# Weight residency and streaming: all second-layer matrices kept in SBUF, all first-layer matrices streamed through five narrower slots, with matching hidden block widths

A Trainium2 kernel in raw Bass, reviewed for correctness before it was run.

## The reference

~~~python
import numpy as np
import jax
import jax.numpy as jnp
def _softmax(x, axis=-1):
    return jax.nn.softmax(x, axis=axis)
def _gelu(x):
    return jax.nn.gelu(x, approximate=True)
def _silu(x):
    return jax.nn.silu(x)
def _sigmoid(x):
    return jax.nn.sigmoid(x)
def _layernorm(x, axis=-1, eps=1e-05):
    m = jnp.mean(x, axis=axis, keepdims=True)
    v = jnp.var(x, axis=axis, keepdims=True)
    return (x - m) / jnp.sqrt(v + eps)
def _scatter_add(tgt, idx, src, axis=0):
    return tgt.at[idx].add(src)
def _segment_sum(src, seg, n):
    return jax.ops.segment_sum(src, seg, n)
kernel_name = 'mk_rec_standalone_d1_rec_r8_13c186'
def setup_inputs(seed: int=0):
    np.random.seed(seed)
    _w = jnp.asarray
    def _rec_inputs():
        import jax
        import jax.numpy as jnp
        _rk = jax.random.key(seed)
        r_x = jax.random.randint(jax.random.fold_in(_rk, 1), (512, 26, 8), 0, 125000, jnp.int32)
        return r_x
    r_x = _rec_inputs()
    def _L0_rec_setup():
        import jax, jax.numpy as jnp
        import numpy as np
        V = 125000
        D = 64
        F = 26
        L = 8
        B = 512
        IN_DIM = F * D
        HIDDENS = (1024, 1024, 512)
        key = jax.random.key(seed)
        ks = jax.random.split(key, 4 + 4 * len(HIDDENS))
        inp = {}
        inp['x'] = jax.random.randint(ks[0], (B, F, L), 0, V, dtype=jnp.int64)
        inp['emb_table'] = jax.random.normal(ks[1], (V, D), dtype=jnp.float32) * 0.01
        ki = 2
        for i, h in enumerate(HIDDENS):
            inp[f'w1_{i}'] = jax.random.normal(ks[ki], (IN_DIM, h), dtype=jnp.float32) * 0.02
            inp[f'b1_{i}'] = jnp.zeros((h,), dtype=jnp.float32)
            inp[f'w2_{i}'] = jax.random.normal(ks[ki + 1], (h, IN_DIM), dtype=jnp.float32) * 0.02
            inp[f'b2_{i}'] = jnp.zeros((IN_DIM,), dtype=jnp.float32)
            ki += 2
        inp['lin_w'] = jax.random.normal(ks[ki], (IN_DIM, 1), dtype=jnp.float32) * 0.02
        inp['lin_b'] = jnp.zeros((1,), dtype=jnp.float32)
        return inp
    _L0_rec_all = _L0_rec_setup()
    _L0_rec_in = {k: v for k, v in _L0_rec_all.items() if k in ('emb_table', 'w1_0', 'b1_0', 'w2_0', 'b2_0', 'w1_1', 'b1_1', 'w2_1', 'b2_1', 'w1_2', 'b1_2', 'w2_2', 'b2_2', 'lin_w', 'lin_b')}
    del _L0_rec_all
    return {'r_x': r_x, 'L0_rec_emb_table': _L0_rec_in['emb_table'], 'L0_rec_w1_0': _L0_rec_in['w1_0'], 'L0_rec_b1_0': _L0_rec_in['b1_0'], 'L0_rec_w2_0': _L0_rec_in['w2_0'], 'L0_rec_b2_0': _L0_rec_in['b2_0'], 'L0_rec_w1_1': _L0_rec_in['w1_1'], 'L0_rec_b1_1': _L0_rec_in['b1_1'], 'L0_rec_w2_1': _L0_rec_in['w2_1'], 'L0_rec_b2_1': _L0_rec_in['b2_1'], 'L0_rec_w1_2': _L0_rec_in['w1_2'], 'L0_rec_b1_2': _L0_rec_in['b1_2'], 'L0_rec_w2_2': _L0_rec_in['w2_2'], 'L0_rec_b2_2': _L0_rec_in['b2_2'], 'L0_rec_lin_w': _L0_rec_in['lin_w'], 'L0_rec_lin_b': _L0_rec_in['lin_b']}
def reference(r_x, L0_rec_emb_table, L0_rec_w1_0, L0_rec_b1_0, L0_rec_w2_0, L0_rec_b2_0, L0_rec_w1_1, L0_rec_b1_1, L0_rec_w2_1, L0_rec_b2_1, L0_rec_w1_2, L0_rec_b1_2, L0_rec_w2_2, L0_rec_b2_2, L0_rec_lin_w, L0_rec_lin_b):
    import jax
    import jax.numpy as jnp
    def _L0_rec_ref(x, emb_table, w1_0, b1_0, w2_0, b2_0, w1_1, b1_1, w2_1, b2_1, w1_2, b1_2, w2_2, b2_2, lin_w, lin_b):
        import jax, jax.numpy as jnp
        import numpy as np
        V = 125000
        D = 64
        F = 26
        L = 8
        B = 512
        IN_DIM = F * D
        HIDDENS = (1024, 1024, 512)
        pooled = emb_table[x].sum(axis=2)
        feat = pooled.reshape(x.shape[0], -1)
        for w1, b1, w2, b2 in ((w1_0, b1_0, w2_0, b2_0), (w1_1, b1_1, w2_1, b2_1), (w1_2, b1_2, w2_2, b2_2)):
            h = jax.nn.relu(feat @ w1 + b1)
            feat = jax.nn.relu(h @ w2 + b2 + feat)
        return jax.nn.sigmoid(feat @ lin_w + lin_b)
    y = _L0_rec_ref(r_x, L0_rec_emb_table, L0_rec_w1_0, L0_rec_b1_0, L0_rec_w2_0, L0_rec_b2_0, L0_rec_w1_1, L0_rec_b1_1, L0_rec_w2_1, L0_rec_b2_1, L0_rec_w1_2, L0_rec_b1_2, L0_rec_w2_2, L0_rec_b2_2, L0_rec_lin_w, L0_rec_lin_b)
    return y
_drawn_inputs = setup_inputs
def setup_inputs(seed=0):
    import zlib
    import numpy as np
    out = dict(_drawn_inputs(seed))
    spreads = {'L0_rec_b1_0': (0.0, 0.8),
     'L0_rec_b2_0': (0.0, 0.429),
     'L0_rec_b1_1': (0.0, 0.8),
     'L0_rec_b2_1': (0.0, 0.8),
     'L0_rec_b1_2': (0.0, 2.0),
     'L0_rec_b2_2': (0.0, 2.0)}
    factors = {'L0_rec_emb_table': 8.0,
     'L0_rec_w1_0': 8.0,
     'L0_rec_w2_0': 8.0,
     'L0_rec_w1_1': 8.0,
     'L0_rec_w1_2': 6.874,
     'L0_rec_w2_2': 3.453}
    for name, (base, spread) in spreads.items():
        noise = np.random.default_rng([zlib.crc32(name.encode()), seed]).standard_normal(out[name].shape)
        drawn = base * np.exp(spread * noise) if base else spread * noise
        out[name] = jnp.asarray(drawn.astype(out[name].dtype))
    for name, factor in factors.items():
        out[name] = (out[name] * factor).astype(out[name].dtype)
    return out
~~~

## The kernel before

This version passed the check below.

~~~python
from contextlib import ExitStack
import concourse.bass as bass
from concourse import mybir
F32 = mybir.dt.float32
I32 = mybir.dt.int32
ALU = mybir.AluOpType
ACT = mybir.ActivationFunctionType
AX = mybir.AxisListType
P = 128
BATCH, FIELDS, LOOKUPS, DIM = 512, 26, 8, 64
IN_DIM = FIELDS * DIM
HIDDENS = (1024, 1024, 512)
FC = IN_DIM // P
FPC = P // DIM
HC = [h // P for h in HIDDENS]
QUADS = 4
QCHUNKS = FC // QUADS
REST = P // QUADS
QUAD = QCHUNKS * P + REST
LOOP_TILES = 2
TILES = [128, 128, 128, 64, 64]
FULL = TILES.count(P)
REDUCED_AFTER = [[1, 1, 1, 1, 1, 1], [1, 1, 1, 1, 1, 1], [2, 2, 3, 2, 1, 1], [1, 1, 1, 1, 1, 1], [0] * 6]
BAG_UNITS = [[4, 4, 4, 1]] * FULL + [[7, 6], [4, 3, 2, 2, 1, 1]]
DMAS = FPC * LOOKUPS
ROUNDS = FULL + 1
ROW_BUFS = 5
PAIRS = [(k, min(k + 2, FC)) for k in range(0, FC, 2)]
AHEAD = 2
SLABS = FC + HC[0] + FC
SLOTS = 7
BANKWISE = 4
IDENT, HALVES, CONSTS = 0, P, P + P // 2
B1 = [0, HC[0], HC[0] + HC[1]]
B2 = [sum(HC) + FC * n for n in range(3)]
LIN_W = sum(HC) + 3 * FC
PARAMS = LIN_W + FC
class Tile:
    def __init__(self, i):
        self.m = TILES[i]
        self.side = P // self.m
        self.f_blocks = QUADS // self.side
        self.f_units = self.f_blocks + 1
        self.bag_units = BAG_UNITS[i]
        self.reduced_after = REDUCED_AFTER[i]
        self.last = i == len(TILES) - 1
    def h_width(self, n):
        return min(512, HIDDENS[n] // self.side // 2)
    def h_blocks(self, n):
        return HIDDENS[n] // self.side // self.h_width(n)
    def h_order(self, n):
        per, blocks = self.h_width(n) // P, self.h_blocks(n)
        return [((j * blocks + s) * per + i, s) for s in range(blocks) for j in range(self.side) for i in range(per)]
    def f_order(self):
        out = [(QCHUNKS * (j * self.f_blocks + s) + i, s)
               for s in range(self.f_blocks) for j in range(self.side) for i in range(QCHUNKS)]
        return out + [(FC - 1, self.f_blocks)]
    def bag_order(self):
        return [(k, u) for u, n in enumerate(self.bag_units) for k in range(sum(self.bag_units[:u]), sum(self.bag_units[:u]) + n)]
    def units_before(self, n, features=False):
        return sum(self.h_blocks(i) + self.f_units for i in range(n)) + (self.h_blocks(n) if features else 0)
    def banks_before(self, n, features=False):
        return sum(self.h_blocks(i) + self.f_blocks for i in range(n)) + (self.h_blocks(n) if features else 0)
    def slabs(self):
        return ([(("w1", 0), k) for k in range(FC)] + [(("w2", 0), k) for k, _ in self.h_order(0)]
                + [(("w1", 1), k) for k, _ in self.f_order()])
def slot_loads(slot):
    return len(range(slot, SLABS, SLOTS))
def buf_units(buf):
    return len(range(buf, FC, ROW_BUFS))
class Base:
    def __init__(self, index, tile_number):
        self.index = index
        self.tile = Tile(tile_number)
        if tile_number < FULL:
            first = Tile(0)
            self.units = index * first.units_before(3)
            self.banks = index * first.banks_before(3)
            self.batches = index * first.m
            self.bag_units = index * len(first.bag_units)
        else:
            before = [Tile(i) for i in range(tile_number)]
            self.units = sum(x.units_before(3) for x in before)
            self.banks = sum(x.banks_before(3) for x in before)
            self.batches = sum(x.m for x in before)
            self.bag_units = sum(len(x.bag_units) for x in before)
def over_tiles(eng, body):
    with eng.Fori(0, LOOP_TILES) as t:
        body(Base(t, 0))
    for t in range(LOOP_TILES, len(TILES)):
        body(Base(t, t))
def of_block(ap, tile, per, blocks, s):
    return ap.rearrange("p (j s i) b -> p s i j b", j=tile.side, s=blocks, i=per)[:, s]
def by_side(ap, tile, per):
    return ap[:, 0:per * P].rearrange("p (i j b) -> p i j b", i=per, j=tile.side)
def recommender(nc, idx_d, table_d, consts_d, params_d, lin_b_d, w1_d, w2_d, out_d):
    with ExitStack() as ctx:
        def sb(name, shape, dt=F32):
            return ctx.enter_context(nc.sbuf_tensor(name, shape, dt))
        def sem(name):
            return ctx.enter_context(nc.semaphore(name))
        idx_all = sb("idx_all", [P, ROUNDS * FC * DMAS], I32)
        idx_now = sb("idx_now", [P, FC * DMAS], I32)
        rows = [sb(f"rows{i}", [P, DMAS * DIM]) for i in range(ROW_BUFS)]
        bags = sb("bags", [P, FC, P])
        feat = sb("feat", [P, FC, P])
        hidden = sb("hidden", [P, max(HC), P])
        by_batch = sb("by_batch", [P, QUADS * QUAD])
        summed = [sb(f"summed{i}", [P, 512]) for i in range(2)]
        consts = sb("consts", [P, CONSTS])
        params = sb("params", [P, PARAMS])
        lin_b = sb("lin_b", [1, 1])
        y = sb("y", [1, BATCH])
        slots = [sb(f"slot{i}", [P, IN_DIM]) for i in range(SLOTS)]
        kept = {("w2", 1): sb("kept_w2_1", [P, HC[1], IN_DIM]),
                ("w1", 2): sb("kept_w1_2", [P, FC, HIDDENS[2]]),
                ("w2", 2): sb("kept_w2_2", [P, HC[2], IN_DIM])}
        ident = consts[:, IDENT:IDENT + P]
        halves = consts[:, HALVES:HALVES + P // 2]
        def bank(name):
            return ctx.enter_context(nc.psum_tensor(name, [P, 512], F32))
        acc = [bank(f"acc{i}") for i in range(QUADS)]
        turned = [bank(f"turned{i}") for i in range(2)]
        lin_ps = bank("lin_ps")
        idx_in = sem("idx_in")
        small_in = sem("small_in")
        kept_in = {("w2", 1): sem("kept_w2_1_in"), ("w1", 2): sem("kept_w1_2_in"), ("w2", 2): sem("kept_w2_2_in")}
        slot_in = [sem(f"slot_in{i}") for i in range(SLOTS)]
        slabs_used = sem("slabs_used")
        idx_copied = sem("idx_copied")
        rows_in = [sem(f"rows_in{i}") for i in range(ROW_BUFS)]
        rows_added = sem("rows_added")
        bags_ready = sem("bags_ready")
        bags_turned = sem("bags_turned")
        bags_copied = sem("bags_copied")
        bank_done = sem("bank_done")
        bank_copied = sem("bank_copied")
        unit_turned = sem("unit_turned")
        unit_added = sem("unit_added")
        unit_ready = sem("unit_ready")
        residual_ready = sem("residual_ready")
        lin_done = sem("lin_done")
        y_ready = sem("y_ready")
        stored = sem("stored")
        block = ctx.enter_context(nc.Block())
        @block.sync
        def _(sp):
            sp.dma_start(idx_all[:, :], idx_d).then_inc(idx_in, 16)
            sp.dma_start(consts[:, :], consts_d).then_inc(small_in, 16)
            sp.dma_start(params[:, :], params_d).then_inc(small_in, 16)
            sp.dma_start(lin_b[:, :], lin_b_d).then_inc(small_in, 16)
            def load(tile, i):
                (kind, n), k = tile.slabs()[i]
                source = (w1_d if kind == "w1" else w2_d)[n][k * P:(k + 1) * P, :]
                sp.dma_start(slots[i % SLOTS][:, 0:source.shape[1]], source).then_inc(slot_in[i % SLOTS], 16)
            for i in range(SLOTS):
                load(Tile(0), i)
            def body(base):
                for i in range(SLOTS, SLABS):
                    sp.wait_ge(slabs_used, base.index * SLABS + i - SLOTS + 1)
                    load(base.tile, i)
                if not base.tile.last:
                    for i in range(SLOTS):
                        sp.wait_ge(slabs_used, base.index * SLABS + max(range(i, SLABS, SLOTS)) + 1)
                        load(base.tile, i)
            over_tiles(sp, body)
            sp.wait_ge(y_ready, len(TILES))
            sp.dma_start(out_d, y[:, :]).then_inc(stored, 16)
            sp.wait_ge(stored, 16)
        @block.gpsimd
        def _(pool):
            def copy_indices(round_, pair):
                begin, end = (k * DMAS for k in PAIRS[pair])
                nc.gpsimd.tensor_copy(idx_now[:, begin:end],
                                      idx_all[:, bass.ds(round_ * (FC * DMAS) + begin, end - begin)],
                                      ).then_inc(idx_copied, 1)
            def gather(round_, pair, units_added, last=False):
                begin, end = PAIRS[pair]
                pool.wait_ge(idx_copied, round_ * len(PAIRS) + pair + 1)
                if units_added is not None:
                    pool.wait_ge(rows_added, units_added)
                if not last:
                    if pair + 1 < len(PAIRS):
                        copy_indices(round_, pair + 1)
                    else:
                        copy_indices(round_ + 1, 0)
                for k in range(begin, end):
                    for g in range(DMAS):
                        nc.gpsimd.indirect_dma_start(
                            rows[k % ROW_BUFS][:, g * DIM:(g + 1) * DIM], None, table_d,
                            bass.IndirectOffsetOnAxis(ap=idx_now[:, k * DMAS + g:k * DMAS + g + 1], axis=0),
                        ).then_inc(rows_in[k % ROW_BUFS], 16)
            def rest_of_round(round_, last=False):
                for pair in range(AHEAD, len(PAIRS)):
                    gather(round_, pair, round_ * FC + PAIRS[pair][1] - ROW_BUFS, last and pair == len(PAIRS) - 1)
            pool.wait_ge(idx_in, 16)
            copy_indices(0, 0)
            for pair in range(AHEAD):
                gather(0, pair, None)
            with pool.Fori(0, ROUNDS - 1) as round_:
                rest_of_round(round_)
                for pair in range(AHEAD):
                    held = max(u for k in range(*PAIRS[pair]) for u in range(k, FC, ROW_BUFS))
                    gather(round_ + 1, pair, round_ * FC + held + 1)
            rest_of_round(ROUNDS - 1, last=True)
        @block.vector
        def _(dve):
            def add_rows(index, k, tile):
                if tile.side == 1:
                    round_, unit, part, parts = index, k, 0, 1
                else:
                    round_, (unit, part), parts = FULL, divmod((index - FULL) * FC + k, 2), 2
                buf, size = unit % ROW_BUFS, DMAS * DIM // parts
                dve.wait_ge(rows_in[buf], round_ * (16 * DMAS * buf_units(buf)) + 16 * DMAS * (unit // ROW_BUFS + 1))
                reduce = nc.vector.tensor_reduce(
                    bags[:, k, :].rearrange("p (f d) -> p f d", f=FPC),
                    rows[buf][:, part * size:(part + 1) * size].rearrange("p (f l d) -> p f d l", f=FPC, d=DIM),
                    AX.X, ALU.add).then_inc(bags_ready, 1)
                if part == parts - 1:
                    dve.wait_ge(bags_ready, index * FC + k + 1)
                    dve.sem_inc(rows_added, 1)
            def add(unit, u, out, turned_ap, other):
                dve.wait_ge(unit_turned, unit + 1)
                if u >= 2:
                    dve.wait_ge(unit_ready, unit - 1)
                nc.vector.tensor_tensor(out, turned_ap, other, ALU.add).then_inc(unit_added, 1)
            def body(base):
                tile, m = base.tile, base.tile.m
                after = Tile(base.index + 1) if isinstance(base.index, int) and not tile.last else Tile(0)
                for k in range(early(base), FC):
                    add_rows(base.index, k, tile)
                done = 0
                for n in range(3):
                    blocks, per = tile.h_blocks(n), tile.h_width(n) // P
                    bias = params[:, B1[n]:B1[n] + HC[n]].unsqueeze(2).to_broadcast([P, HC[n], m])
                    for s in range(blocks):
                        u = tile.units_before(n) + s
                        add(base.units + u, u, by_side(summed[u % 2], tile, per), by_side(turned[u % 2], tile, per),
                            of_block(bias, tile, per, blocks, s))
                    dve.wait_ge(bank_done, base.banks + tile.banks_before(n, True))
                    nc.vector.tensor_tensor(feat[:, :, 0:m], feat[:, :, 0:m],
                                            params[:, B2[n]:B2[n] + FC].unsqueeze(2).to_broadcast([P, FC, m]),
                                            ALU.add).then_inc(residual_ready, 1)
                    for _ in range(tile.reduced_after[2 * n]):
                        add_rows(base.index + 1, done, after)
                        done += 1
                    dve.wait_ge(residual_ready, base.index * 3 + n + 1)
                    for s in range(tile.f_blocks):
                        u = tile.units_before(n, True) + s
                        add(base.units + u, u, by_side(summed[u % 2], tile, QCHUNKS),
                            by_side(turned[u % 2], tile, QCHUNKS),
                            of_block(feat[:, 0:FC - 1, 0:m], tile, QCHUNKS, tile.f_blocks, s))
                    u = tile.units_before(n, True) + tile.f_blocks
                    add(base.units + u, u, summed[u % 2][:, 0:m], turned[u % 2][:, 0:m], feat[:, FC - 1, 0:m])
                    for _ in range(tile.reduced_after[2 * n + 1]):
                        add_rows(base.index + 1, done, after)
                        done += 1
            def early(base):
                if not isinstance(base.index, int):
                    return sum(REDUCED_AFTER[0])
                return sum(REDUCED_AFTER[base.index - 1])
            dve.wait_ge(small_in, 48)
            for k in range(sum(REDUCED_AFTER[0])):
                add_rows(0, k, Tile(0))
            over_tiles(dve, body)
        @block.scalar
        def _(act):
            for matrix in kept:
                kind, n = matrix
                source = (w1_d if kind == "w1" else w2_d)[n]
                act.dma_start(kept[matrix][:, :, :], source.rearrange("(k p) n -> p k n", p=P)).then_inc(kept_in[matrix], 16)
            def copy_bags(base, u):
                tile, m = base.tile, base.tile.m
                begin = sum(tile.bag_units[:u])
                count = tile.bag_units[u]
                act.wait_ge(bags_turned, base.bag_units + u + 1)
                nc.scalar.activation(feat[:, begin:begin + count, 0:m],
                                     turned[u % 2][:, 0:count * m].rearrange("p (k b) -> p k b", k=count),
                                     ACT.Copy).then_inc(bags_copied, 1)
            def copy_bank(bank_index, s, width):
                act.wait_ge(bank_done, bank_index + 1)
                nc.scalar.activation(by_batch[:, s * width:(s + 1) * width], acc[s][:, 0:width],
                                     ACT.Copy).then_inc(bank_copied, 1)
            def rectify(unit, out, source):
                act.wait_ge(unit_added, unit + 1)
                nc.scalar.activation(out, source, ACT.Relu).then_inc(unit_ready, 1)
            def layer(base, first_bank, first_unit, blocks, per, width, target):
                tile = base.tile
                for s in range(blocks + 1):
                    if s < blocks:
                        copy_bank(base.banks + first_bank + s, s, width)
                    if s:
                        u = first_unit + s - 1
                        rectify(base.units + u, of_block(target, tile, per, blocks, s - 1),
                                by_side(summed[u % 2], tile, per))
            def body(base):
                tile, m = base.tile, base.tile.m
                for u in range(len(tile.bag_units)):
                    copy_bags(base, u)
                for n in range(3):
                    layer(base, tile.banks_before(n), tile.units_before(n), tile.h_blocks(n), tile.h_width(n) // P,
                          tile.h_width(n), hidden[:, 0:HC[n], 0:m])
                    layer(base, tile.banks_before(n, True), tile.units_before(n, True), tile.f_blocks, QCHUNKS, QUAD,
                          feat[:, 0:FC - 1, 0:m])
                    u = tile.units_before(n, True) + tile.f_blocks
                    rectify(base.units + u, feat[:, FC - 1, 0:m], summed[u % 2][:, 0:m])
                act.wait_ge(lin_done, base.index + 1)
                nc.scalar.activation(y[0:1, bass.ds(base.batches, m)], lin_ps[0:1, 0:m], ACT.Sigmoid,
                                     bias=lin_b[0:1, 0:1]).then_inc(y_ready, 1)
            over_tiles(act, body)
        @block.tensor
        def _(pe):
            def turn_bags(base, u):
                tile, m = base.tile, base.tile.m
                begin = sum(tile.bag_units[:u])
                count = tile.bag_units[u]
                pe.wait_ge(bags_ready, base.index * FC + begin + count)
                if u >= 2:
                    pe.wait_ge(bags_copied, base.bag_units + u - 1)
                for i in range(count):
                    out, bag = turned[u % 2][:, i * m:(i + 1) * m], bags[:, begin + i, :]
                    if tile.side == 1:
                        last = nc.tensor.transpose(out, bag, ident)
                    else:
                        last = nc.tensor.matmul(out, bag, halves, start=True, stop=True)
                last.then_inc(bags_turned, 1)
            def turn(base, u, bank_index, s, width, per, after_slab=False):
                pe.wait_ge(bank_copied, bank_index + 1)
                if u >= 2:
                    pe.wait_ge(unit_added, base.units + u - 1)
                for i in range(per):
                    last = nc.tensor.transpose(turned[u % 2][:, i * P:(i + 1) * P],
                                               by_batch[:, s * width + i * P:s * width + (i + 1) * P], ident)
                    if i == 0 and after_slab:
                        last.then_inc(slabs_used, 1)
                last.then_inc(unit_turned, 1)
            def turn_rest(base, n):
                tile, m = base.tile, base.tile.m
                u = tile.units_before(n, True) + tile.f_blocks
                pe.wait_ge(unit_added, base.units + u - 1)
                for j in range(tile.side):
                    for s in range(tile.f_blocks):
                        q, rest = j * tile.f_blocks + s, s * QUAD + QCHUNKS * P
                        last = nc.tensor.matmul(turned[u % 2][q * REST:(q + 1) * REST, 0:m],
                                                by_batch[:, rest:rest + REST], ident[:, j * m:(j + 1) * m],
                                                start=True, stop=True)
                last.then_inc(unit_turned, 1)
            def product(base, matrix, order, source, before_unit, width, blocks, first_bank, first_unit, slab,
                        bankwise=BANKWISE):
                tile, m = base.tile, base.tile.m
                def weights_at(at):
                    if slab is None:
                        return kept[matrix][:, order[at][0], :]
                    return slots[(slab + at) % SLOTS]
                def arrive(at):
                    before_unit(order[at][1], at == 0 or order[at][1] != order[at - 1][1])
                    if slab is not None:
                        slot = (slab + at) % SLOTS
                        pe.wait_ge(slot_in[slot], base.index * (16 * slot_loads(slot)) + 16 * ((slab + at) // SLOTS + 1))
                def step(at, s):
                    for j in range(tile.side):
                        column = (j * blocks + s) * width
                        last = nc.tensor.matmul(acc[s][j * m:(j + 1) * m, 0:width], source[:, order[at][0], 0:m],
                                                weights_at(at)[:, column:column + width],
                                                start=at == 0, stop=at == len(order) - 1)
                    return last
                whole = len(order) - bankwise
                for at in range(whole):
                    arrive(at)
                    for s in range(blocks):
                        last = step(at, s)
                    if slab is not None:
                        last.then_inc(slabs_used, 1)
                for s in range(blocks):
                    for at in range(whole, len(order)):
                        if s == 0:
                            arrive(at)
                        last = step(at, s)
                        if at == len(order) - 1:
                            last.then_inc(bank_done, 1)
                        elif slab is not None and s == blocks - 1:
                            last.then_inc(slabs_used, 1)
                        if s and at - whole == (bankwise - 1) // 2:
                            turn(base, first_unit + s - 1, base.banks + first_bank + s - 1, s - 1, width, width // P)
                turn(base, first_unit + blocks - 1, base.banks + first_bank + blocks - 1, blocks - 1, width,
                     width // P, after_slab=slab is not None)
            def body(base):
                tile, m = base.tile, base.tile.m
                def bags_first(u, new):
                    if new:
                        if tile.last or u == 0:
                            turn_bags(base, u)
                        if not tile.last and u + 1 < len(tile.bag_units):
                            turn_bags(base, u + 1)
                        pe.wait_ge(bags_copied, base.bag_units + u + 1)
                def hidden_first(n):
                    def before_unit(u, new):
                        if new:
                            pe.wait_ge(unit_ready, base.units + tile.units_before(n) + u + 1)
                    return before_unit
                def features_first(n):
                    def before_unit(u, new):
                        if new and u == 1:
                            turn_rest(base, n)
                        if new:
                            pe.wait_ge(unit_ready, base.units + tile.units_before(n, True) + u + 1)
                    return before_unit
                for n in range(3):
                    product(base, ("w1", n), tile.f_order() if n else tile.bag_order(), feat,
                            features_first(n - 1) if n else bags_first, tile.h_width(n), tile.h_blocks(n),
                            tile.banks_before(n), tile.units_before(n), (0, FC + HC[0], None)[n],
                            1 if tile.last and not n else BANKWISE)
                    product(base, ("w2", n), tile.h_order(n), hidden, hidden_first(n), QUAD, tile.f_blocks,
                            tile.banks_before(n, True), tile.units_before(n, True), FC if n == 0 else None)
                before_unit, seen = features_first(2), None
                for at, (k, unit) in enumerate(tile.f_order()):
                    before_unit(unit, unit != seen)
                    seen = unit
                    last = nc.tensor.matmul(lin_ps[0:1, 0:m], params[:, LIN_W + k:LIN_W + k + 1], feat[:, k, 0:m],
                                            start=at == 0, stop=at == FC - 1)
                last.then_inc(lin_done, 1)
            pe.wait_ge(small_in, 48)
            for matrix in kept_in:
                pe.wait_ge(kept_in[matrix], 16)
            over_tiles(pe, body)
def kernel(**inputs):
    import numpy as np
    import concourse.bacc as bacc
    from concourse.bass_utils import run_bass_kernel_spmd
    def given(name):
        return np.ascontiguousarray(inputs["L0_rec_" + name])
    x = np.asarray(inputs["r_x"])
    full, half = x[:FULL * P], x[FULL * P:]
    full = full.reshape(FULL, P, FIELDS * LOOKUPS).transpose(1, 0, 2).reshape(P, -1)
    half = half.reshape(-1, P // 2, FIELDS, 2, LOOKUPS // 2).transpose(3, 1, 0, 2, 4).reshape(P, -1)
    idx = np.ascontiguousarray(np.concatenate([full, half], axis=1))
    consts = np.zeros((P, CONSTS), np.float32)
    consts[:, IDENT:IDENT + P] = np.eye(P)
    consts[:, HALVES:HALVES + P // 2] = np.tile(np.eye(P // 2), (2, 1))
    def on_partitions(a):
        return a.reshape(-1, P).T
    params = np.ascontiguousarray(np.concatenate(
        [on_partitions(given(f"b1_{n}")) for n in range(3)] + [on_partitions(given(f"b2_{n}")) for n in range(3)]
        + [on_partitions(given("lin_w"))], axis=1))
    def quads(w):
        rows = w.shape[0]
        whole = w[:, :QUADS * QCHUNKS * P].reshape(rows, QUADS, QCHUNKS * P)
        rest = w[:, QUADS * QCHUNKS * P:].reshape(rows, QUADS, REST)
        return np.ascontiguousarray(np.concatenate([whole, rest], axis=2).reshape(rows, IN_DIM))
    arrays = {"idx": idx, "table": given("emb_table"), "consts_in": consts, "params_in": params,
              "lin_b_in": given("lin_b").reshape(1, 1)}
    for n in range(3):
        arrays[f"w1_{n}"] = given(f"w1_{n}")
        arrays[f"w2_{n}"] = quads(given(f"w2_{n}"))
    nc = bacc.Bacc("TRN2", target_bir_lowering=False, num_devices=1)
    d = {name: nc.dram_tensor(name, a.shape, mybir.dt.from_np(a.dtype), kind="ExternalInput").ap()
         for name, a in arrays.items()}
    out = nc.dram_tensor("out", (1, BATCH), F32, kind="ExternalOutput").ap()
    recommender(nc, d["idx"], d["table"], d["consts_in"], d["params_in"], d["lin_b_in"],
                [d[f"w1_{n}"] for n in range(3)], [d[f"w2_{n}"] for n in range(3)], out)
    r = run_bass_kernel_spmd(nc, [arrays], core_ids=[0])
    return r.results[0]["out"].reshape(BATCH, 1)
~~~

## The change

The kernel keeps the three W2 matrices in SBUF for the whole run and streams the three W1 matrices in 128-row slabs through a ring of five slots, each 1024 columns wide. Every tile then uses 39 slabs, 13 slabs per layer. It loads 133,120 bytes per partition instead of 159,744. Hidden blocks are at least 256 columns wide, so each block turn has at least two transposes: the first can release the last slab and the last can announce the unit.

~~~diff
--- before.py
+++ after.py
@@ -26,10 +26,10 @@
 ROUNDS = FULL + 1
 ROW_BUFS = 5
 PAIRS = [(k, min(k + 2, FC)) for k in range(0, FC, 2)]
 AHEAD = 2
-SLABS = FC + HC[0] + FC
-SLOTS = 7
+SLABS = len(HIDDENS) * FC
+SLOTS = 5
 BANKWISE = 4
 IDENT, HALVES, CONSTS = 0, P, P + P // 2
 B1 = [0, HC[0], HC[0] + HC[1]]
 B2 = [sum(HC) + FC * n for n in range(3)]
@@ -44,9 +44,9 @@
         self.bag_units = BAG_UNITS[i]
         self.reduced_after = REDUCED_AFTER[i]
         self.last = i == len(TILES) - 1
     def h_width(self, n):
-        return min(512, HIDDENS[n] // self.side // 2)
+        return min(512, max(256, HIDDENS[n] // self.side // 2))
     def h_blocks(self, n):
         return HIDDENS[n] // self.side // self.h_width(n)
     def h_order(self, n):
         per, blocks = self.h_width(n) // P, self.h_blocks(n)
@@ -61,10 +61,9 @@
         return sum(self.h_blocks(i) + self.f_units for i in range(n)) + (self.h_blocks(n) if features else 0)
     def banks_before(self, n, features=False):
         return sum(self.h_blocks(i) + self.f_blocks for i in range(n)) + (self.h_blocks(n) if features else 0)
     def slabs(self):
-        return ([(("w1", 0), k) for k in range(FC)] + [(("w2", 0), k) for k, _ in self.h_order(0)]
-                + [(("w1", 1), k) for k, _ in self.f_order()])
+        return [(n, k) for n in range(len(HIDDENS)) for k, _ in (self.f_order() if n else self.bag_order())]
 def slot_loads(slot):
     return len(range(slot, SLABS, SLOTS))
 def buf_units(buf):
     return len(range(buf, FC, ROW_BUFS))
@@ -110,12 +109,10 @@
         consts = sb("consts", [P, CONSTS])
         params = sb("params", [P, PARAMS])
         lin_b = sb("lin_b", [1, 1])
         y = sb("y", [1, BATCH])
-        slots = [sb(f"slot{i}", [P, IN_DIM]) for i in range(SLOTS)]
-        kept = {("w2", 1): sb("kept_w2_1", [P, HC[1], IN_DIM]),
-                ("w1", 2): sb("kept_w1_2", [P, FC, HIDDENS[2]]),
-                ("w2", 2): sb("kept_w2_2", [P, HC[2], IN_DIM])}
+        slots = [sb(f"slot{i}", [P, max(HIDDENS)]) for i in range(SLOTS)]
+        w2 = [sb(f"w2_{n}_sb", [P, HC[n], IN_DIM]) for n in range(3)]
         ident = consts[:, IDENT:IDENT + P]
         halves = consts[:, HALVES:HALVES + P // 2]
         def bank(name):
             return ctx.enter_context(nc.psum_tensor(name, [P, 512], F32))
@@ -123,9 +120,9 @@
         turned = [bank(f"turned{i}") for i in range(2)]
         lin_ps = bank("lin_ps")
         idx_in = sem("idx_in")
         small_in = sem("small_in")
-        kept_in = {("w2", 1): sem("kept_w2_1_in"), ("w1", 2): sem("kept_w1_2_in"), ("w2", 2): sem("kept_w2_2_in")}
+        w2_in = [sem(f"w2_{n}_in") for n in range(3)]
         slot_in = [sem(f"slot_in{i}") for i in range(SLOTS)]
         slabs_used = sem("slabs_used")
         idx_copied = sem("idx_copied")
         rows_in = [sem(f"rows_in{i}") for i in range(ROW_BUFS)]
@@ -149,10 +146,10 @@
             sp.dma_start(consts[:, :], consts_d).then_inc(small_in, 16)
             sp.dma_start(params[:, :], params_d).then_inc(small_in, 16)
             sp.dma_start(lin_b[:, :], lin_b_d).then_inc(small_in, 16)
             def load(tile, i):
-                (kind, n), k = tile.slabs()[i]
-                source = (w1_d if kind == "w1" else w2_d)[n][k * P:(k + 1) * P, :]
+                n, k = tile.slabs()[i]
+                source = w1_d[n][k * P:(k + 1) * P, :]
                 sp.dma_start(slots[i % SLOTS][:, 0:source.shape[1]], source).then_inc(slot_in[i % SLOTS], 16)
             for i in range(SLOTS):
                 load(Tile(0), i)
             def body(base):
@@ -264,12 +261,10 @@
                 add_rows(0, k, Tile(0))
             over_tiles(dve, body)
         @block.scalar
         def _(act):
-            for matrix in kept:
-                kind, n = matrix
-                source = (w1_d if kind == "w1" else w2_d)[n]
-                act.dma_start(kept[matrix][:, :, :], source.rearrange("(k p) n -> p k n", p=P)).then_inc(kept_in[matrix], 16)
+            for n in range(3):
+                act.dma_start(w2[n][:, :, :], w2_d[n].rearrange("(k p) n -> p k n", p=P)).then_inc(w2_in[n], 16)
             def copy_bags(base, u):
                 tile, m = base.tile, base.tile.m
                 begin = sum(tile.bag_units[:u])
                 count = tile.bag_units[u]
@@ -344,14 +339,14 @@
                         last = nc.tensor.matmul(turned[u % 2][q * REST:(q + 1) * REST, 0:m],
                                                 by_batch[:, rest:rest + REST], ident[:, j * m:(j + 1) * m],
                                                 start=True, stop=True)
                 last.then_inc(unit_turned, 1)
-            def product(base, matrix, order, source, before_unit, width, blocks, first_bank, first_unit, slab,
+            def product(base, n, order, source, before_unit, width, blocks, first_bank, first_unit, slab,
                         bankwise=BANKWISE):
                 tile, m = base.tile, base.tile.m
                 def weights_at(at):
                     if slab is None:
-                        return kept[matrix][:, order[at][0], :]
+                        return w2[n][:, order[at][0], :]
                     return slots[(slab + at) % SLOTS]
                 def arrive(at):
                     before_unit(order[at][1], at == 0 or order[at][1] != order[at - 1][1])
                     if slab is not None:
@@ -405,24 +400,24 @@
                         if new:
                             pe.wait_ge(unit_ready, base.units + tile.units_before(n, True) + u + 1)
                     return before_unit
                 for n in range(3):
-                    product(base, ("w1", n), tile.f_order() if n else tile.bag_order(), feat,
+                    product(base, n, tile.f_order() if n else tile.bag_order(), feat,
                             features_first(n - 1) if n else bags_first, tile.h_width(n), tile.h_blocks(n),
-                            tile.banks_before(n), tile.units_before(n), (0, FC + HC[0], None)[n],
+                            tile.banks_before(n), tile.units_before(n), n * FC,
                             1 if tile.last and not n else BANKWISE)
-                    product(base, ("w2", n), tile.h_order(n), hidden, hidden_first(n), QUAD, tile.f_blocks,
-                            tile.banks_before(n, True), tile.units_before(n, True), FC if n == 0 else None)
+                    product(base, n, tile.h_order(n), hidden, hidden_first(n), QUAD, tile.f_blocks,
+                            tile.banks_before(n, True), tile.units_before(n, True), None)
                 before_unit, seen = features_first(2), None
                 for at, (k, unit) in enumerate(tile.f_order()):
                     before_unit(unit, unit != seen)
                     seen = unit
                     last = nc.tensor.matmul(lin_ps[0:1, 0:m], params[:, LIN_W + k:LIN_W + k + 1], feat[:, k, 0:m],
                                             start=at == 0, stop=at == FC - 1)
                 last.then_inc(lin_done, 1)
             pe.wait_ge(small_in, 48)
-            for matrix in kept_in:
-                pe.wait_ge(kept_in[matrix], 16)
+            for n in range(3):
+                pe.wait_ge(w2_in[n], 16)
             over_tiles(pe, body)
 def kernel(**inputs):
     import numpy as np
     import concourse.bacc as bacc
~~~

## The check

The check is the build for the chip, then a run in the instruction-level simulator with its race detector on. The run must end, and the outputs must be finite and agree with the reference within bounds. The ways it can end:

A. it passes
B. a data race: two accesses to the same memory (SBUF, PSUM or DRAM) that nothing orders, a PSUM bank conflict among them
C. a semaphore race: a wait that different increments can meet, or an increment or clear that is not ordered with a wait and can change what the wait sees
D. deadlock or hang: instructions wait on each other for ever, whether the build finds the cycle, the simulator stops, or the run times out
E. NaN or inf turns up in an output or on the way
F. wrong values: finite, but they differ from the reference by more than the check allows
G. a read of memory that was never written or still holds another tile's data, or an access out of bounds
H. the build refuses the kernel: no space, an operand or instruction that the hardware rules do not allow, or a check of the builder such as low-precision accumulation
I. the chip stops the program with an error

## The review, before the run

**SBUF space.** The unchanged buffers take about 55,936 bytes per partition. The slots take 5 × 4096 = 20,480. W2 takes 53,248 + 53,248 + 26,624 = 133,120. The total is about 209,536, against 209,024 before. The Trainium skill's SBUF page gives about 208 KiB (212,992) usable on trn2, so roughly 3.4 KB remain. A sixth slot would not fit.

**Slab counts.** `SLABS` is 39. Each W1 product increments `slabs_used` 9 times in the `whole` loop, 3 times on the last block of the bankwise part, and once in `turn(..., after_slab=True)`, which makes 13. The last tile's first product uses `bankwise` 1 and gives 12 + 0 + 1 = 13. Three products give 39 per tile, matching `base.index * SLABS`.

**Slot reuse.** Slab i waits for `i - SLOTS + 1` used slabs, so slab i−5 is finished. The preload for the next tile waits for 36, 37, 38, 39 and 35, which are the last users of slots 0 to 4. `slot_loads` gives 8, 8, 8, 8, 7, and the PE wait uses the same stride. Each slot has only one load in flight.

**Ring deadlock.** The bankwise part holds four slabs at once, and there are five slots. Slab 12 of a product needs 8 earlier slabs of that product released; the `whole` loop has released 9. The last release waits for `bank_copied` and `unit_added`, and neither depends on SP. No cycle found.

**Slab order.** `slabs()` uses `bag_order` for layer 0 and `f_order` otherwise, the same lists that PE passes to `product`. The preload uses `base.tile` rather than the next tile. Slabs 0 to 4 are rows k = 0 to 4 of `w1_0` for every tile, so this is harmless even from tile 2 to tile 3.

**Half tiles, layer 2: the place that deserves the least trust.** `h_width(2)` becomes 256, so `h_blocks` is 1 and `per` is 2. Units per tile go from 15 to 14 and banks from 12 to 11. All engines take both totals from `units_before` and `banks_before`. The units are h2 = 10 and f2 = 11, 12, 13, so the `u % 2` alternation continues.
- Chunk order is 0 to 3, and the columns are `j * 256`. `of_block` factors 4 as 2·1·2 consistently for bias and hidden.
- With one hidden block, DVE no longer waits directly on unit 9 before the `residual_ready` addition. PE waits for unit 9 before the row-12 matmul, whose completion raises `bank_done`; DVE waits for that count. The feature write and the PE reads are therefore both ordered before the update.
- `turned[0]` for unit 10 waits until unit 8 is added. `summed[0]` waits until unit 8 is ready. `summed[1]` for unit 11 waits for unit 9.
- W2 writes `acc[0]` and `acc[1]` only after `unit_ready` for unit 10. ACT's copy of `acc[0]` precedes that, and `acc[1]` was drained in layer 1.
- `by_batch[:, 0:256]` is overwritten only after `bank_done`, which follows `turn_rest` and earlier turns on PE.
- With `per` = 2, the `slabs_used` and `unit_turned` increments sit on different transposes. The old width of 128 would have put both on one.

**W2 residency.** Each matrix has its own semaphore, and PE waits for 16 on all three before any tile. The matrices are never rewritten. All three pass through `quads`, so columns `(j * blocks + s) * 416` keep their meaning.

**Uninitialised or stale reads.** Layer 2 loads and reads only columns 0 to 511 of a slot. The other half is never touched there.

**Bounds, dtypes and numerics.** Widths are at most 512 FP32, one bank. Everything stays FP32. The contraction order is that of the passing version.

**Unchanged and safe.** Gather rounds, row buffers, bag turns, `lin_ps` and the output store keep their counts.

Chances: A 93%, B 1.5%, C 1%, D 1.5%, E 0.3%, F 1%, G 0.4%, H 1.2%, I 0.1%.
Forecast: A.

## The result

The version passed the check.

## Why

The build and the simulator run both ended cleanly, so the space, count and ordering questions are settled for this version as far as this check tests them. The explanation rests on the code; no run with a part left out is shown.

**Space.** Five slots of 4096 bytes and 133,120 bytes of W2 bring the total to about 209,536 bytes per partition. That is 512 more than the version before, and the build accepted it. By the same sum a sixth slot gives about 213,632, above the 212,992 the review took as usable; that is not run.

**Ring of slots.** In a W1 product with `bankwise` 4 the bankwise part comes after `whole` = 9 slabs, each released by `last.then_inc(slabs_used, 1)`. With two blocks, the pass for s = 0 calls `arrive(at)` for the last four slabs, and their releases come later in code order. The thirteenth slab can be loaded once nine slabs of the product, less one, are released: `i - SLOTS + 1` asks for 8. With `SLOTS` = 3 it would ask for 10. PE would then wait in `arrive` for a load, while SP waited for a release that PE reaches only after that wait: a deadlock by the code, not run.

**Release counts.** A W1 product gives 9 + 3 + 1 = 13 increments, and the last tile's first product gives 12 + 0 + 1. Three products give 39 per tile, which is the stride in `base.index * SLABS`. One increment missing per tile would leave SP waiting for a count that PE never reaches.

**Half tiles, layer 2.** W1 of this layer was kept before and is now streamed, so its last turn runs with `after_slab`. There `if i == 0 and after_slab` puts one increment on the first transpose and `last.then_inc(unit_turned, 1)` puts one on the last. At the old width of 128, `per` is 1 and both fall on one instruction. `max(256, ...)` avoids that. How the builder treats two increments on one instruction is not shown.

The wider block leaves 14 units and 11 banks per half tile. DVE, ACT and PE all derive these from `h_blocks`, so the bases stay in step. A literal 15 or 12 in one engine would have shifted its waits for the last tile.

**The residual addition.** DVE's own waits on `unit_ready` before it now reach only unit 8. Unit 9 is covered through PE. `features_first` makes PE wait for unit 9 before the matmul of chunk 12. That product's `bank_done` follows, and DVE waits for `base.banks + tile.banks_before(n, True)`. Had PE not waited there, its matmul of chunk 12 could have read that chunk before ACT wrote it.

**Tile boundary.** The first half tile now ends on unit 13, in `turned[1]` and `summed[1]`, instead of unit 14. The next tile's units 0 and 1 skip the waits under `if u >= 2`. This is safe because PE waits for `unit_ready` of units 11, 12 and 13 within the final product, each before the matmuls that read that unit, and the next tile's turns follow it on PE. DVE's first addition waits for such a turn.

**Preload across tiles.** SP loads the next tile's first five slabs with `load(base.tile, i)`. `bag_order` yields k = 0 to 12 for every tile, so the rows agree even between a full and a half tile. A layer-0 order whose first five rows differed between those two tiles would have given wrong weights.

**Not settled.** No timing is shown, so whether the smaller stream gains anything is open. The size of the numerical error is not printed either.

## On a chip

Nothing shown ran on a chip, so execution there and real DMA timing are open. The half tiles still open two accumulation groups in one bank, on partitions 0 to 63 and 64 to 127; the Trainium skill's PSUM page says groups in different quadrants of a bank are independent, which supports this without testing it.

## The review in hindsight

The forecast was right. The deciding step was to follow the new one-block layer of the half tiles through every engine. In particular, the review saw that DVE "no longer waits directly on unit 9" and closed the gap through PE's wait and `bank_done`. The slab counts, including the last tile's 12 + 0 + 1, also hold.

One statement is wrong: "The contraction order is that of the passing version." For half tiles in layer 2, `h_order` used to give chunks 0, 2, 1, 3, with `per` 1 and two blocks. It now gives 0, 1, 2, 3, as the review itself says under layer 2. The same products are summed in another FP32 order, so only rounding can differ, and the check passed.

One place was left out. The unit total of a half tile went from odd to even, so the first half tile ends on the other `turned` and `summed` buffer. Units 0 and 1 of the next tile take no reuse wait, so this needed a line; PE's waits within the final product supply it.

The stated load of 133,120 bytes per partition is per tile, which the intent does not say.

## What to carry to other kernels

When a change alters how many blocks a layer has, recompute unit and bank totals per tile and recheck every wait that relied on an extra block, tile boundaries included. A direct wait that disappears must be replaced by a chain that can be quoted line by line. When a streaming ring shrinks, compare the slabs held at once with the slots, and find the release that the latest load needs.
